# A change to a kernel

A Trainium2 kernel in Tile for eight cores. Each change is traced through the code before it is run; then its result is given, and at the end why.

## The reference

~~~python
import numpy as np
import jax
import jax.numpy as jnp
def _softmax(x, axis=-1):
    return jax.nn.softmax(x, axis=axis)
def _gelu(x):
    return jax.nn.gelu(x, approximate=True)
def _silu(x):
    return jax.nn.silu(x)
def _sigmoid(x):
    return jax.nn.sigmoid(x)
def _layernorm(x, axis=-1, eps=1e-05):
    m = jnp.mean(x, axis=axis, keepdims=True)
    v = jnp.var(x, axis=axis, keepdims=True)
    return (x - m) / jnp.sqrt(v + eps)
def _scatter_add(tgt, idx, src, axis=0):
    return tgt.at[idx].add(src)
def _segment_sum(src, seg, n):
    return jax.ops.segment_sum(src, seg, n)
kernel_name = 'mk_xattn_seq_d1_seqx_r2_d6ad87'
def setup_float32(seed: int=0):
    np.random.seed(seed)
    _w = jnp.asarray
    def _rec_inputs():
        import jax
        import jax.numpy as jnp
        _rk = jax.random.key(0)
        x = -0.000719 + 1.001 * jax.random.normal(jax.random.fold_in(_rk, 1), (4, 2048, 640), jnp.float32)
        _lenS = 2048 - jax.random.randint(jax.random.fold_in(_rk, 7), (4,), 0, max(1, 2048 // 4) + 1, jnp.int32)
        _lenS2 = 77 - jax.random.randint(jax.random.fold_in(_rk, 8), (4,), 0, max(1, 77 // 4) + 1, jnp.int32)
        _ctx_2048P = jax.random.normal(jax.random.fold_in(_rk, 11), (4, 16, 1024), jnp.float32)
        _ctx_2048c = jax.random.dirichlet(jax.random.fold_in(_rk, 511), 0.3 * jnp.ones((16,), jnp.float32), (4, 77))
        _ctx_2048t = jnp.einsum('bsk,bkd->bsd', _ctx_2048c, _ctx_2048P)
        _ctx_2048t = _ctx_2048t * jax.lax.rsqrt(jnp.mean(jnp.square(_ctx_2048t)) + 1e-12) * 0.953939
        ctx_2048 = 0.00257118 + 0.99863 * (_ctx_2048t + 0.3 * jax.random.normal(jax.random.fold_in(_rk, 611), (4, 77, 1024), jnp.float32))
        fside_S_0 = jax.random.uniform(jax.random.fold_in(_rk, 12), (2048,), jnp.float32, 0.0, 0.999706)
        return (x, ctx_2048, fside_S_0)
    x, ctx_2048, fside_S_0 = _rec_inputs()
    def _L0_xattn_setup():
        import jax, jax.numpy as jnp
        import numpy as np
        HEADS = 20
        NUM_TOKENS = 4
        IP_SCALE = 1.0
        SEM_SCALE = 0.5
        RESCALE = 1.0
        EPS = 1e-12
        def _l2norm(x, axis=-1):
            n = jnp.sqrt(jnp.sum(x * x, axis=axis, keepdims=True))
            return x / jnp.maximum(n, EPS)
        key = jax.random.key(0)
        ks = jax.random.split(key, 10)
        B, S, C = (2, 512, 640)
        T, E = (81, 1024)
        inp = {'hidden_states': jax.random.normal(ks[0], (B, S, C), jnp.float32), 'encoder_hidden_states': jax.random.normal(ks[1], (B, T, E), jnp.float32), 'spatial_mask': jax.random.uniform(ks[2], (S,), jnp.float32), 'W_q': jax.random.normal(ks[3], (C, C), jnp.float32) * C ** (-0.5), 'W_k': jax.random.normal(ks[4], (E, C), jnp.float32) * E ** (-0.5), 'W_v': jax.random.normal(ks[5], (E, C), jnp.float32) * E ** (-0.5), 'W_k_ip': jax.random.normal(ks[6], (E, C), jnp.float32) * E ** (-0.5), 'W_v_ip': jax.random.normal(ks[7], (E, C), jnp.float32) * E ** (-0.5), 'W_out': jax.random.normal(ks[8], (C, C), jnp.float32) * C ** (-0.5), 'b_out': jnp.zeros((C,), jnp.float32)}
        return inp
    _L0_xattn_all = _L0_xattn_setup()
    _L0_xattn_in = {k: v for k, v in _L0_xattn_all.items() if k in ('W_q', 'W_k', 'W_v', 'W_k_ip', 'W_v_ip', 'W_out', 'b_out')}
    del _L0_xattn_all
    return {'x': x, 'ctx_2048': ctx_2048, 'fside_S_0': fside_S_0, 'L0_xattn_W_q': _L0_xattn_in['W_q'], 'L0_xattn_W_k': _L0_xattn_in['W_k'], 'L0_xattn_W_v': _L0_xattn_in['W_v'], 'L0_xattn_W_k_ip': _L0_xattn_in['W_k_ip'], 'L0_xattn_W_v_ip': _L0_xattn_in['W_v_ip'], 'L0_xattn_W_out': _L0_xattn_in['W_out'], 'L0_xattn_b_out': _L0_xattn_in['b_out']}
def reference_float32(x, ctx_2048, fside_S_0, L0_xattn_W_q, L0_xattn_W_k, L0_xattn_W_v, L0_xattn_W_k_ip, L0_xattn_W_v_ip, L0_xattn_W_out, L0_xattn_b_out):
    import jax
    import jax.numpy as jnp
    def _L0_xattn_ref(hidden_states, encoder_hidden_states, spatial_mask, W_q, W_k, W_v, W_k_ip, W_v_ip, W_out, b_out):
        import jax, jax.numpy as jnp
        import numpy as np
        HEADS = 20
        NUM_TOKENS = 4
        IP_SCALE = 1.0
        SEM_SCALE = 0.5
        RESCALE = 1.0
        EPS = 1e-12
        def _l2norm(x, axis=-1):
            n = jnp.sqrt(jnp.sum(x * x, axis=axis, keepdims=True))
            return x / jnp.maximum(n, EPS)
        B, S, C = hidden_states.shape
        H = HEADS
        Dh = C // H
        attn_scale = Dh ** (-0.5)
        residual = hidden_states
        text_ehs = encoder_hidden_states[:, :-NUM_TOKENS]
        ip_ehs = encoder_hidden_states[:, -NUM_TOKENS:]
        def heads(x):
            return x.reshape(B, -1, H, Dh).transpose(0, 2, 1, 3)
        q = heads(hidden_states @ W_q)
        k_t = heads(text_ehs @ W_k)
        v_t = heads(text_ehs @ W_v)
        scores_t = jnp.einsum('bhsd,bhtd->bhst', q, k_t) * attn_scale
        probs_t = jax.nn.softmax(scores_t, axis=-1)
        text_out = jnp.einsum('bhst,bhtd->bhsd', probs_t, v_t)
        text_out = text_out.transpose(0, 2, 1, 3).reshape(B, S, C)
        k_ip = heads(ip_ehs @ W_k_ip)
        v_ip = heads(ip_ehs @ W_v_ip)
        attn_scores = jnp.einsum('bhsd,bhnd->bhsn', q, k_ip) * attn_scale
        qsem = jnp.einsum('bhst,bte->bhse', probs_t, text_ehs)
        qsem = _l2norm(qsem)
        ip_n = _l2norm(ip_ehs)
        sem = jnp.einsum('bhse,bne->bhsn', qsem, ip_n)
        sem = jax.lax.stop_gradient(sem)
        fused = attn_scores + SEM_SCALE * sem
        probs_ip = jax.nn.softmax(fused, axis=-1)
        probs_ip = probs_ip * spatial_mask[None, None, :, None]
        ip_out = jnp.einsum('bhsn,bhnd->bhsd', probs_ip, v_ip)
        ip_out = ip_out.transpose(0, 2, 1, 3).reshape(B, S, C)
        out = text_out + IP_SCALE * ip_out
        out = out @ W_out + b_out
        out = out + residual
        return out / RESCALE
    x = _L0_xattn_ref(x, ctx_2048, fside_S_0, L0_xattn_W_q, L0_xattn_W_k, L0_xattn_W_v, L0_xattn_W_k_ip, L0_xattn_W_v_ip, L0_xattn_W_out, L0_xattn_b_out)
    return x
_drawn_inputs = setup_float32
def setup_float32(seed=0):
    import zlib
    import numpy as np
    out = dict(_drawn_inputs(seed))
    spreads = {'L0_xattn_b_out': (0.0, 0.1)}
    factors = {}
    for name, (base, spread) in spreads.items():
        noise = np.random.default_rng([zlib.crc32(name.encode()), seed]).standard_normal(out[name].shape)
        drawn = base * np.exp(spread * noise) if base else spread * noise
        out[name] = jnp.asarray(drawn.astype(out[name].dtype))
    for name, factor in factors.items():
        out[name] = (out[name] * factor).astype(out[name].dtype)
    return out
def setup_inputs():
    return {k: jnp.asarray(v).astype(jnp.bfloat16) for k, v in setup_float32(0).items()}
def reference(**inputs):
    out = reference_float32(**{k: v.astype(jnp.float32) for k, v in inputs.items()})
    return jax.tree.map(lambda v: v.astype(jnp.bfloat16), out)
~~~

## The kernel

This version passes the check below.

~~~python
from contextlib import ExitStack
import numpy as np
import concourse.bass as bass
from concourse import mybir
from concourse.kernels.custom_comms import collective as chip_collective
from concourse.libnrt import PhysicalAddress, get_dma_mask_from_physical, logical_to_physical_core_id
BF = mybir.dt.bfloat16
F32 = mybir.dt.float32
ALU = mybir.AluOpType
ACTF = mybir.ActivationFunctionType
AX = mybir.AxisListType
H, D, C, E, T, NIP = 20, 32, 640, 1024, 73, 4
CT = T + NIP
G = 5
EPS2 = 1e-24
LNS = 2.0 ** 18
SCALE = 32 ** -0.5
ROWS = 1024
GX = T + 5
KV = GX + NIP
CHUNKS = [(0, 256), (256, 256), (512, 256), (768, 256)]
NMAX = 256
NEB = 3
Z_LO, Z_HI, Q_HI = 0.5, 2.0 ** 15, 2.0 ** 45
def input_shard_spec():
    ab = ("core_a", "core_b")
    return {
        "x": (ab, "hbm", None),
        "ctx_2048": (ab, None, None),
        "fside_S_0": ("hbm",),
    }
def kernel(tc, ins, outs):
    nc = tc.nc
    out = outs[0]
    x = ins["x"].rearrange("a s c -> (a s) c")
    ctx = ins["ctx_2048"].rearrange("a t e -> (a t) e")
    mask = ins["fside_S_0"]
    wq_d, wk_d, wv_d = ins["L0_xattn_W_q"], ins["L0_xattn_W_k"], ins["L0_xattn_W_v"]
    wki_d, wvi_d = ins["L0_xattn_W_k_ip"], ins["L0_xattn_W_v_ip"]
    wo_d, bo_d = ins["L0_xattn_W_out"], ins["L0_xattn_b_out"]
    NT = ROWS // 128
    of = out.rearrange("b s c -> (b s) c").rearrange("(r t p) c -> p r t c", r=8, p=128)
    with (
        tc.sbuf_pool(name="const", bufs=1) as cp,
        tc.sbuf_pool(name="work", bufs=2) as wp,
        tc.psum_pool(name="ps", bufs=2) as pp,
    ):
        early = ExitStack()
        ep = early.enter_context(tc.sbuf_pool(name="early", bufs=1, side="right"))
        nc.scalar.preload_act_table_set("natural_log_exp_and_others")
        xn = cp.tile([128, NT, C], BF, name="xn")
        xv = x.rearrange("(t p) c -> p t c", p=128)
        ctxn = cp.tile([CT, E], BF, name="ctxn")
        wq = cp.tile([128, 5, C], BF, name="wq")
        wk = ep.tile([128, 8, C], BF, name="wk")
        wki = ep.tile([128, 8, C], BF, name="wki")
        wv = ep.tile([128, 8, C], BF, name="wv")
        wvi = ep.tile([128, 8, C], BF, name="wvi")
        wo = cp.tile([128, 5, C], BF, name="wo")
        bb = cp.tile([128, C], BF, name="bb")
        mk = cp.tile([NT, 128], BF, name="mk")
        def wview(w):
            return w.rearrange("(k p) c -> p k c", p=128)
        T0 = CHUNKS[0][1] // 128
        XT = [(c0 // 128, (c0 + n) // 128) for c0, n in CHUNKS]
        def load_x(i):
            nc.sync.dma_start(out=xn[:, XT[i][0] : XT[i][1]], in_=xv[:, XT[i][0] : XT[i][1]])
        load_x(0)
        nc.sync.dma_start(out=ctxn[:], in_=ctx)
        nc.sync.dma_start(out=wq[:], in_=wview(wq_d))
        nc.sync.dma_start(out=wk[:, 0:4], in_=wview(wk_d)[:, 0:4])
        nc.sync.dma_start(out=wk[:, 4:8], in_=wview(wk_d)[:, 4:8])
        load_x(1)
        nc.sync.dma_start(out=mk[:], in_=mask[:].rearrange("(t p) -> t p", p=128))
        nc.sync.dma_start(out=wki[:], in_=wview(wki_d))
        load_x(2)
        nc.sync.dma_start(out=wv[:], in_=wview(wv_d))
        nc.sync.dma_start(out=wvi[:], in_=wview(wvi_d))
        for i in range(3, len(CHUNKS)):
            load_x(i)
        nc.sync.dma_start(out=wo[:], in_=wview(wo_d))
        nc.sync.dma_start(out=bb[:], in_=bo_d[:].unsqueeze(0).broadcast_to([128, C]))
        wu = cp.tile([128, 512], BF, name="wu")
        nc.vector.memset(wu[:], 0.0)
        def select(t, pattern, base, fill, op, mult=1):
            nc.gpsimd.affine_select(out=t, in_=t, pattern=pattern, compare_op=op, fill=fill, base=base, channel_multiplier=mult)
        ident = cp.tile([128, 128], BF, name="ident")
        nc.gpsimd.memset(ident[:], 0.0)
        select(ident[:], [[-1, 128]], 0, 1.0, ALU.not_equal)
        ones = cp.tile([128, T], BF, name="ones")
        nc.gpsimd.memset(ones[:], 1.0)
        pick = cp.tile([GX, 6], BF, name="pick")
        nc.gpsimd.memset(pick[:], 0.0)
        select(pick[:], [[-1, 6]], -72, 1.0, ALU.not_equal)
        nc.gpsimd.memset(pick[:, 0:1], 1.0)
        select(pick[:, 0:1], [[0, 1]], 72, 0.0, ALU.is_ge, mult=-1)
        eb = [cp.tile([128, H, NMAX], BF, name=f"eb{i}") for i in range(NEB)]
        two_ones = float(np.frombuffer(np.uint32(0x3F803F80).tobytes(), np.float32)[0])
        def ones_rows(e_):
            for g in range(G):
                nc.gpsimd.memset(e_[64:128, 4 * g : 4 * g + 4].bitcast(F32), two_ones)
        ones_rows(eb[0])
        hm = cp.tile([80, H, D], BF, name="hm")
        nc.gpsimd.memset(hm[:], 1.0)
        select(hm[:], [[-4, H], [0, D]], 0, 0.0, ALU.is_ge)
        select(hm[:], [[4, H], [0, D]], 3, 0.0, ALU.is_ge, mult=-1)
        for e_ in eb[1:]:
            ones_rows(e_)
        selrb = cp.tile([128, H, D], BF, name="selrb")
        nc.gpsimd.memset(selrb[:], 0.0)
        select(selrb[:], [[-1, H], [0, D]], -80, 1.0, ALU.not_equal)
        selrz = cp.tile([128, H, D], BF, name="selrz")
        nc.gpsimd.memset(selrz[:], 0.0)
        select(selrz[:], [[-1, H], [0, D]], 0, 1.0, ALU.not_equal)
        mkf = cp.tile([128, NT], F32, name="mkf")
        pas = [cp.tile([128, NMAX // 128, 128], BF, name=f"pa{i}") for i in range(2)]
        rzbs = [cp.tile([128, NMAX // 128, 128], BF, name=f"rzb{i}") for i in range(2)]
        for p_ in pas + rzbs:
            nc.gpsimd.memset(p_[:], 0.0)
        selm = cp.tile([128, G, T], BF, name="selm")
        nc.gpsimd.memset(selm[:], 0.0)
        for j in range(4):
            select(selm[:], [[-1, G], [0, T]], -32 * j, 1.0, ALU.not_equal)
        negm = cp.tile([128, 2, 4, 32], BF, name="negm")
        nc.gpsimd.memset(negm[:], 0.0)
        nhalf = cp.tile([128, 2 * H], F32, name="nhalf")
        nc.gpsimd.memset(nhalf[:], -0.5)
        zst = cp.tile([128, 3, len(CHUNKS)], F32, name="zst")
        safe = cp.tile([128, 4], F32, name="safe")
        safes = cp.tile([128, 8], F32, name="safes")
        onef = cp.tile([128, 1], F32, name="onef")
        nc.gpsimd.memset(onef[:], 1.0)
        bad = cp.tile([1, 1], mybir.dt.int32, name="bad")
        cT = cp.tile([128, 8, CT], BF, name="cT")
        cTv = ep.tile([128, 8, KV], BF, name="cTv")
        cTi = ep.tile([128, 8, KV], BF, name="cTi")
        nc.gpsimd.memset(cTv[:], 0.0)
        nc.gpsimd.memset(cTi[:], 0.0)
        repl = cp.tile([KV, H, NIP], BF, name="repl")
        nc.gpsimd.memset(repl[:], 0.0)
        select(repl[:], [[0, H], [-1, NIP]], -GX, 1.0, ALU.not_equal)
        cip2 = cp.tile([128, 8, NIP], BF, name="cip2")
        gx = cp.tile([128, GX], BF, name="gx")
        nc.vector.memset(gx[:], 0.0)
        nip = cp.tile([T, NIP], F32, name="nip")
        kT = cp.tile([128, G, T], BF, name="kT")
        kib = cp.tile([128, G, 4, NIP], BF, name="kib")
        vsb = cp.tile([128, C], BF, name="vsb")
        nc.vector.memset(vsb[:], 0.0)
        vall = cp.tile([KV, C], BF, name="vall")
        vib = cp.tile([128, H, D], BF, name="vib")
        nc.vector.memset(vib[:], 0.0)
        def mbank(dt=F32, n=512):
            return pp.tile([128, n], dt, name="mb", tag="m", bufs=3)
        def ctx_unit():
            pst = pp.tile([128, 8, 80], BF, name="pst", tag="m", bufs=3)
            for k in range(8):
                nc.tensor.transpose(pst[:, k, 0:CT], ctxn[:, 128 * k : 128 * k + 128], ident[0:CT, 0:CT])
            nc.vector.tensor_copy(out=cT[:], in_=pst[:, :, 0:CT])
            nc.vector.tensor_tensor(out=cip2[:], in0=cT[:, :, T:CT], in1=cT[:, :, T:CT], op=ALU.mult)
        def gram_unit():
            psg = mbank()
            for k in range(8):
                nc.tensor.matmul(psg[0:T, 0:CT], cT[:, k, 0:T], cT[:, k, :], start=(k == 0), stop=(k == 7))
            psn = mbank()
            for k in range(8):
                nc.tensor.matmul(psn[0:T, 0:NIP], ones[:, 0:T], cip2[:, k, :], start=(k == 0), stop=(k == 7))
            nc.vector.tensor_scalar(out=nip[:], in0=psn[0:T, 0:NIP], scalar1=EPS2, scalar2=None, op0=ALU.max)
            nc.scalar.activation(out=nip[:], in_=nip[:], func=ACTF.Ln, scale=LNS)
            nc.scalar.activation(out=nip[:], in_=nip[:], func=ACTF.Exp, scale=-0.5)
            nc.vector.tensor_copy(out=gx[0:T, 0:T], in_=psg[0:T, 0:T])
            nc.vector.scalar_tensor_tensor(out=gx[0:T, T:CT], in0=psg[0:T, T:CT], scalar=0.5 * LNS, in1=nip[:], op0=ALU.mult, op1=ALU.mult)
            nc.vector.memset(gx[0:T, CT:GX], 1.0)
        def k_unit():
            ps = mbank()
            for k in range(8):
                for g in range(G):
                    nc.tensor.matmul(ps[:, T * g : T * g + T], wk[:, k, 128 * g : 128 * g + 128], cT[:, k, 0:T], start=(k == 0 and g == 0), stop=(k == 7), skip_group_check=True)
            nc.vector.tensor_scalar(out=kT[:].rearrange("p g t -> p (g t)"), in0=ps[:, 0 : G * T], scalar1=SCALE, scalar2=None, op0=ALU.mult)
        def mask_unit():
            ps = mbank(BF)
            nc.tensor.transpose(ps[:, 0:NT], mk[:], ident[0:NT, 0:NT])
            nc.vector.tensor_copy(out=mkf[:], in_=ps[:, 0:NT])
        def ki_unit():
            nc.gpsimd.tensor_copy(out=cTv[:, :, 0:T], in_=cT[:, :, 0:T])
            nc.gpsimd.tensor_copy(out=cTi[:, :, GX:KV], in_=cT[:, :, T:CT])
            nc.vector.memset(kib[:], 0.0)
            ps = mbank()
            for g in range(G):
                for k in range(8):
                    nc.tensor.matmul(ps[:, 4 * g : 4 * g + 4], wki[:, k, 128 * g : 128 * g + 128], cT[:, k, T:CT], start=(k == 0), stop=(k == 7))
            psv = ps[:, 0 : 4 * G].rearrange("p (g n) -> p g n", n=NIP)
            for j in range(4):
                nc.vector.tensor_scalar(out=kib[32 * j : 32 * j + 32, :, j, :], in0=psv[32 * j : 32 * j + 32], scalar1=SCALE, scalar2=None, op0=ALU.mult)
        def v_unit(hf):
            cs = slice(320 * hf, 320 * hf + 320)
            ps2 = mbank()
            for k in range(8):
                nc.tensor.matmul(ps2[0:KV, 0:320], cTv[:, k], wv[:, k, cs], start=(k == 0), stop=False)
            for k in range(8):
                nc.tensor.matmul(ps2[0:KV, 0:320], cTi[:, k], wvi[:, k, cs], start=False, stop=(k == 7))
            nc.scalar.copy(out=vsb[0:T, cs], in_=ps2[0:T, 0:320])
            nc.vector.tensor_copy(out=vall[:, cs], in_=ps2[0:KV, 0:320])
        def vi_unit(hf):
            cs = slice(320 * hf, 320 * hf + 320)
            ps2 = mbank()
            nc.tensor.matmul(ps2[0:80, 0:320], repl[:].rearrange("p h n -> p (h n)"), vall[:, cs], start=True, stop=True)
            nc.vector.tensor_tensor(
                out=vib[0:80, 10 * hf : 10 * hf + 10],
                in0=ps2[0:80, 0:320].rearrange("p (h d) -> p h d", d=D),
                in1=hm[:, 10 * hf : 10 * hf + 10],
                op=ALU.mult,
            )
        def flag_unit():
            nc.vector.tensor_reduce(out=safe[:, 0:1], in_=zst[:, 0], axis=AX.X, op=ALU.min)
            nc.vector.tensor_reduce(out=safe[:, 1:2], in_=zst[:, 1], axis=AX.X, op=ALU.max)
            nc.vector.tensor_reduce(out=safe[:, 2:3], in_=zst[:, 2], axis=AX.X, op=ALU.max)
            nc.vector.tensor_scalar(out=safe[:, 0:1], in0=safe[:, 0:1], scalar1=Z_LO, scalar2=None, op0=ALU.is_ge)
            nc.vector.scalar_tensor_tensor(out=safe[:, 0:1], in0=safe[:, 1:2], scalar=Z_HI, in1=safe[:, 0:1], op0=ALU.is_le, op1=ALU.mult)
            nc.vector.scalar_tensor_tensor(out=safe[:, 3:4], in0=safe[:, 2:3], scalar=Q_HI, in1=safe[:, 0:1], op0=ALU.is_le, op1=ALU.mult)
        def flag_send():
            cc = late_s["cc"]
            cc.remote_dma_broadcast_einops(safes[:], safe[:, 3:4], remote_sem=cc.sems[NT], repeat="R p f -> S p (R f)")
        def flag_recv():
            cc = late_s["cc"]
            cc.wait_inc(cc.sems[NT], 16, acquire=[safes[:]])
            ps = mbank()
            nc.tensor.matmul(ps[0:1, 0:8], onef[:], safes[:], start=True, stop=True)
            tot = wp.tile([1, 1], F32, name="tot", bufs=1)
            nc.vector.tensor_reduce(out=tot[:], in_=ps[0:1, 0:8], axis=AX.X, op=ALU.add)
            nc.vector.tensor_scalar(out=bad[:], in0=tot[:], scalar1=1024.0, scalar2=None, op0=ALU.not_equal)
        NCH = len(CHUNKS)
        S = [dict() for _ in range(NCH)]
        def x_unit(ci, c):
            t0, n = CHUNKS[ci]
            if c == 0:
                S[ci]["xT"] = wp.tile([128, 5, NMAX], BF, name="xT", bufs=1)
                S[ci]["qT"] = wp.tile([128, 5, NMAX], BF, name="qT")
            xT = S[ci]["xT"]
            ps = mbank(BF)
            for t in range(n // 128):
                nc.tensor.transpose(ps[:, 128 * t : 128 * t + 128], xn[:, t0 // 128 + t, 128 * c : 128 * c + 128], ident[:])
            if ci == 0 and c % 2:
                nc.vector.tensor_copy(out=xT[:, c, 0:n], in_=ps[:, 0:n])
            else:
                nc.scalar.copy(out=xT[:, c, 0:n], in_=ps[:, 0:n])
        def q_unit(ci, g):
            t0, n = CHUNKS[ci]
            ps = mbank()
            for k in range(5):
                nc.tensor.matmul(ps[:, 0:n], wq[:, k, 128 * g : 128 * g + 128], S[ci]["xT"][:, k, 0:n], start=(k == 0), stop=(k == 4))
            nc.scalar.copy(out=S[ci]["qT"][:, g, 0:n], in_=ps[:, 0:n])
        def e_score(ci, g):
            t0, n = CHUNKS[ci]
            tiles = [pp.tile([128, 512], F32, name="pss", tag="sg", bufs=4) for _ in range(4)]
            for j in range(4):
                r = slice(32 * j, 32 * j + 32)
                nc.tensor.matmul(tiles[j][0:T, 0:n], kT[r, g], S[ci]["qT"][r, g, 0:n], start=True, stop=True)
            for j in range(4):
                nc.scalar.activation(out=eb[ci % NEB][0:T, 4 * g + j, 0:n], in_=tiles[j][0:T, 0:n], func=ACTF.Exp)
        def e_gram(ci, g):
            t0, n = CHUNKS[ci]
            e = eb[ci % NEB]
            w = wp.tile([GX, 4, NMAX], BF, name="w", bufs=2)
            S[ci]["w", g] = w
            for j in range(4):
                h = 4 * g + j
                pg = pp.tile([128, 512], F32, name="pge", tag="sg", bufs=4)
                nc.tensor.matmul(pg[0:GX, 0:n], gx[:], e[:, h, 0:n], start=True, stop=True)
                nc.vector.tensor_tensor(out=w[:, j, 0:n], in0=pg[0:GX, 0:n], in1=e[0:GX, h, 0:n], op=ALU.mult)
        def e_pick(ci, g):
            t0, n = CHUNKS[ci]
            tt = n // 128
            if g == 0:
                S[ci]["pw"] = pp.tile([128, 512], F32, name="pw", tag="wo", bufs=1)
            pwv = S[ci]["pw"][:, 0 : tt * 120].rearrange("p (t h s) -> p t h s", t=tt, h=H)
            w = S[ci].pop(("w", g))
            for j in range(4):
                for t in range(tt):
                    nc.tensor.matmul(pwv[:, t, 4 * g + j], w[:, j, 128 * t : 128 * t + 128], pick[:], start=True, stop=True)
        def ip_pool_units(ci):
            t0, n = CHUNKS[ci]
            tt = n // 128
            tt0 = t0 // 128
            th = tt * H
            d = {}
            bc = [128, th, NIP]
            def sm(name, *shape):
                return wp.tile([128, 4 * H, *shape], F32, name=name)[:, 0:th]
            def th2(a):
                return a.rearrange("p (t h) -> p t h", h=H)
            fast = ci == NCH - 1
            gp = nc.vector if fast else nc.gpsimd
            def c1():
                d["ws"] = ws = wp.tile([128, 4 * H, 6], F32, name="ws")
                nc.scalar.copy(out=ws[:, 0:th], in_=S[ci]["pw"][:, 0 : th * 6].rearrange("p (m s) -> p m s", s=6))
                d["q"], d["ec"], d["z"] = ws[:, 0:th, 0], ws[:, 0:th, 1:5], ws[:, 0:th, 5]
                d["z2"] = sm("z2")
                if fast:
                    gp.scalar_tensor_tensor(out=d["z2"], in0=d["z"], scalar=EPS2, in1=d["z"], op0=ALU.mult, op1=ALU.mult)
                else:
                    nc.scalar.activation(out=d["z2"], in_=d["z"], func=ACTF.Square, scale=EPS2 ** 0.5)
                nc.vector.tensor_tensor(out=d["z2"], in0=d["z2"], in1=d["q"], op=ALU.max)
                psi = mbank()
                for t in range(tt):
                    for g in range(G):
                        nc.tensor.matmul(
                            psi[:, 80 * t + 16 * g : 80 * t + 16 * g + 16],
                            S[ci]["qT"][:, g, 128 * t : 128 * t + 128],
                            kib[:, g].rearrange("p j n -> p (j n)"),
                            start=True, stop=True,
                        )
                d["fi"] = sm("fi", NIP)
                nc.scalar.copy(out=d["fi"], in_=psi[:, 0 : th * NIP].rearrange("p (m n) -> p m n", n=NIP))
            def c2():
                nc.scalar.activation(out=d["z2"], in_=d["z2"], func=ACTF.Ln, scale=LNS)
                nc.scalar.activation(out=d["z2"], in_=d["z2"], func=ACTF.Exp, scale=-0.5)
                d["fv"] = fv = sm("fu", NIP)
                gp.tensor_tensor(out=fv, in0=d["ec"], in1=d["z2"].unsqueeze(2).to_broadcast(bc), op=ALU.mult)
                gp.tensor_tensor(out=fv, in0=d["fi"], in1=fv, op=ALU.add)
                d["lz"] = sm("lz")
                nc.scalar.activation(out=d["lz"], in_=d["z"], func=ACTF.Ln)
                rz = rzbs[ci % 2]
                d["rz"] = rz
                nc.scalar.activation(out=rz[:, 0:tt, 0:H], in_=th2(d["lz"]), func=ACTF.Exp, scale=-1.0)
            def c3():
                pz = mbank(BF)
                for t in range(tt):
                    nc.tensor.transpose(pz[:, 128 * t : 128 * t + 128], d["rz"][:, t], ident[:])
                rzs = wp.tile([128, NMAX], BF, name="rzs")
                nc.scalar.copy(out=rzs[:, 0:n], in_=pz[:, 0:n])
                S[ci]["rzs"] = rzs
                S[ci]["rb"] = wp.tile([128, G, NMAX], BF, name="rball")
            def c4():
                fv = d["fv"]
                d["m2"], d["rs"] = sm("m2", 2), sm("rs")
                nc.vector.tensor_reduce(out=d["rs"], in_=fv, axis=AX.X, op=ALU.max)
                gp.tensor_tensor(out=fv, in0=fv, in1=d["rs"].unsqueeze(2).to_broadcast(bc), op=ALU.subtract)
            def c5():
                fv, rs, m2 = d["fv"], d["rs"], d["m2"]
                nc.scalar.activation(out=fv, in_=fv, func=ACTF.Exp)
                if fast:
                    gp.tensor_reduce(out=rs, in_=fv, axis=AX.X, op=ALU.add)
                else:
                    gp.tensor_tensor(out=m2, in0=fv[:, :, 0:2], in1=fv[:, :, 2:4], op=ALU.add)
                    gp.tensor_tensor(out=rs, in0=m2[:, :, 0], in1=m2[:, :, 1], op=ALU.add)
            def c6():
                rs = d["rs"]
                nc.scalar.activation(out=rs, in_=rs, func=ACTF.Ln)
                gp.tensor_tensor(out=rs, in0=d["lz"], in1=rs, op=ALU.subtract)
            def c7():
                fv, rs = d["fv"], d["rs"]
                nc.scalar.activation(out=rs, in_=rs, func=ACTF.Exp)
                gp.tensor_tensor(
                    out=th2(rs), in0=th2(rs),
                    in1=mkf[:, tt0 : tt0 + tt].unsqueeze(2).to_broadcast([128, tt, H]), op=ALU.mult)
                d["pa"] = pa = pas[ci % 2]
                gp.tensor_tensor(
                    out=pa[:, 0:tt, 0:80].rearrange("p t (h n) -> p t h n", n=NIP),
                    in0=fv.rearrange("p (t h) n -> p t h n", h=H),
                    in1=th2(rs).unsqueeze(3).to_broadcast([128, tt, H, NIP]),
                    op=ALU.mult)
            def c8():
                pt_ = mbank(BF)
                for t in range(tt):
                    nc.tensor.transpose(pt_[:, 128 * t : 128 * t + 128], d["pa"][:, t], ident[:])
                pt = wp.tile([128, NMAX], BF, name="pt")
                nc.scalar.copy(out=pt[:, 0:n], in_=pt_[:, 0:n])
                S[ci]["pt"] = pt
            def cz():
                ws = d["ws"]
                nc.vector.tensor_reduce(out=zst[:, 0, ci : ci + 1], in_=ws[:, 0:th, 5], axis=AX.X, op=ALU.min)
                nc.vector.tensor_reduce(out=zst[:, 1, ci : ci + 1], in_=ws[:, 0:th, 5], axis=AX.X, op=ALU.max)
                nc.vector.tensor_reduce(out=zst[:, 2, ci : ci + 1], in_=ws[:, 0:th, 0], axis=AX.X, op=ALU.max)
            return [c1, c2, c3, c4, c5, c6, c7, c8, cz]
        def r_unit(ci, g):
            t0, n = CHUNKS[ci]
            pr = mbank()
            nc.tensor.matmul(pr[:, 0:n], selrz[:, 4 * g : 4 * g + 4].rearrange("p h d -> p (h d)"), S[ci]["rzs"][:, 0:n], start=True, stop=True)
            nc.scalar.copy(out=S[ci]["rb"][:, g, 0:n], in_=pr[:, 0:n])
        def a_mid_unit(ci, g):
            t0, n = CHUNKS[ci]
            if g == 0:
                S[ci]["aT"] = wp.tile([128, G, NMAX], BF, name="aT")
            pv = mbank()
            nc.tensor.matmul(pv[:, 0:n], vib[:, 4 * g : 4 * g + 4].rearrange("p h d -> p (h d)"), S[ci]["pt"][:, 0:n], start=True, stop=False, skip_group_check=True)
            for j in range(4):
                h = 4 * g + j
                nc.tensor.matmul(pv[32 * j : 32 * j + 32, 0:n], vsb[:, 32 * h : 32 * h + 32], eb[ci % NEB][:, h, 0:n], start=False, stop=(j == 3), skip_group_check=True)
            nc.vector.tensor_tensor(out=S[ci]["aT"][:, g, 0:n], in0=pv[:, 0:n], in1=S[ci]["rb"][:, g, 0:n], op=ALU.mult)
        obs = {}
        def o_unit(ci, t, hf):
            t0, n = CHUNKS[ci]
            ti = t0 // 128 + t
            if hf == 0:
                ob = wp.tile([128, C], BF, name="ob", bufs=4)
                xb = wp.tile([128, C], F32, name="xb", bufs=2)
                nc.gpsimd.tensor_tensor(out=xb[:], in0=xn[:, ti], in1=bb[:], op=ALU.add)
                obs[ti] = ob, xb
            ob, xb = obs[ti]
            ps = mbank()
            cs = slice(320 * hf, 320 * hf + 320)
            aT = S[ci]["aT"]
            for k in range(5):
                nc.tensor.matmul(ps[:, 0:320], aT[:, k, 128 * t : 128 * t + 128], wo[:, k, cs], start=(k == 0), stop=(k == 4))
            nc.vector.tensor_tensor(out=ob[:, cs], in0=ps[:, 0:320], in1=xb[:, cs], op=ALU.add)
            if hf == 1:
                send(ti, ob)
        late_s = {}
        def send(ti, ob):
            everys, cc = late_s["everys"], late_s["cc"]
            ev = everys[ti]
            for arm in tc.SwitchCoreId([mybir.EngineType.Pool, mybir.EngineType.SP], n=256):
                me = arm.logical % 8
                root = arm.logical - me
                dst = logical_to_physical_core_id(root, arm.node_id_4, trn_type="TRN2")
                if me == 0:
                    if ti == 0:
                        cc.wait_entry_barrier(synchronizes=[everys[0][:]])
                    inc = 0
                    for r in range(1, 8):
                        p2 = logical_to_physical_core_id(root + r, arm.node_id_4, trn_type="TRN2")
                        inc += bin(get_dma_mask_from_physical(p2, dst)).count("1")
                    nc.sync.dma_start(out=of[:, 0, ti, :], in_=ob[:])
                    cc.wait_inc(cc.sems[ti], inc, acquire=[ev[:]])
                    nc.sync.dma_start(out=of[:, 1:8, ti, :], in_=ev[:])
                else:
                    pa_ = PhysicalAddress.from_phys(dst, node_id=arm.node_id_4)
                    cc.remote_dma(
                        ev[:, me - 1, :], ob[:], remote_sem=cc.sems[ti], pid=pa_.pnc, routing_id=pa_.rid,
                        dma_engine_mask=get_dma_mask_from_physical(arm.pa.phys, dst),
                    )
        NS = 256
        def exact_chunk(c0, mine):
            t0, tt = c0, NS // 128
            th = tt * H
            e = eb[0]
            xT = wp.tile([128, 5, NMAX], BF, name="xT", bufs=1)
            qT = wp.tile([128, 5, NMAX], BF, name="qT")
            for c in range(5):
                ps = mbank(BF)
                for t in range(tt):
                    nc.tensor.transpose(ps[:, 128 * t : 128 * t + 128], xn[:, t0 // 128 + t, 128 * c : 128 * c + 128], ident[:])
                nc.scalar.copy(out=xT[:, c, 0:NS], in_=ps[:, 0:NS])
            for g in range(G):
                ps = mbank()
                for k in range(5):
                    nc.tensor.matmul(ps[:, 0:NS], wq[:, k, 128 * g : 128 * g + 128], xT[:, k, 0:NS], start=(k == 0), stop=(k == 4))
                nc.scalar.copy(out=qT[:, g, 0:NS], in_=ps[:, 0:NS])
            for t in range(tt):
                for j in range(4):
                    ps = mbank()
                    for g in range(G):
                        nc.tensor.matmul(
                            ps[:, T * g : T * g + T], qT[32 * j : 32 * j + 32, g, 128 * t : 128 * t + 128], kT[32 * j : 32 * j + 32, g],
                            start=True, stop=True)
                    nc.vector.tensor_reduce(
                        out=negm[:, t, j, 0:G], in_=ps[:, 0 : G * T].rearrange("p (g t) -> p g t", t=T),
                        axis=AX.X, op=ALU.max, negate=True)
            ps = mbank(BF)
            for t in range(tt):
                nc.tensor.transpose(ps[:, 128 * t : 128 * t + 128], negm[:, t].rearrange("p j s -> p (j s)"), ident[:])
            mT = wp.tile([128, NS], BF, name="mT", bufs=1)
            nc.vector.tensor_copy(out=mT[:], in_=ps[:, 0:NS])
            pw = pp.tile([128, 512], F32, name="pw", tag="wo", bufs=1)
            pwv = pw[:, 0 : tt * 120].rearrange("p (t h s) -> p t h s", t=tt, h=H)
            for h in range(H):
                g, r = h // 4, slice(32 * (h % 4), 32 * (h % 4) + 32)
                ps = mbank()
                nc.tensor.matmul(ps[0:T, 0:NS], kT[r, g], qT[r, g, 0:NS], start=True, stop=False)
                nc.tensor.matmul(ps[0:T, 0:NS], selm[r, g], mT[r, 0:NS], start=False, stop=True)
                nc.scalar.activation(out=e[0:T, h, 0:NS], in_=ps[0:T, 0:NS], func=ACTF.Exp)
                pg = pp.tile([128, 512], F32, name="pge", tag="sg", bufs=4)
                nc.tensor.matmul(pg[0:GX, 0:NS], gx[:], e[:, h, 0:NS], start=True, stop=True)
                w = wp.tile([GX, 4, NMAX], BF, name="w", bufs=2)[:, 0]
                nc.vector.tensor_tensor(out=w[:, 0:NS], in0=pg[0:GX, 0:NS], in1=e[0:GX, h, 0:NS], op=ALU.mult)
                for t in range(tt):
                    nc.tensor.matmul(pwv[:, t, h], w[:, 128 * t : 128 * t + 128], pick[:], start=True, stop=True)
            ws = wp.tile([128, 4 * H, 6], F32, name="ws")
            nc.scalar.copy(out=ws[:, 0:th], in_=pw[:, 0 : th * 6].rearrange("p (m s) -> p m s", s=6))
            q_, ec, z = ws[:, 0:th, 0], ws[:, 0:th, 1:5], ws[:, 0:th, 5]
            psi = mbank()
            for t in range(tt):
                for g in range(G):
                    nc.tensor.matmul(
                        psi[:, 80 * t + 16 * g : 80 * t + 16 * g + 16], qT[:, g, 128 * t : 128 * t + 128],
                        kib[:, g].rearrange("p j n -> p (j n)"), start=True, stop=True)
            pa = pas[0]
            z2 = wp.tile([128, 4 * H], F32, name="z2")[:, 0:th]
            zm = wp.tile([128, 4 * H], F32, name="zm")[:, 0:th]
            rs = wp.tile([128, 4 * H], F32, name="rs")[:, 0:th]
            fv = wp.tile([128, 4 * H, NIP], F32, name="fu")[:, 0:th]
            bc = [128, th, NIP]
            nc.vector.tensor_tensor(out=z2, in0=z, in1=z, op=ALU.mult)
            nc.vector.scalar_tensor_tensor(out=z2, in0=z2, scalar=EPS2, in1=q_, op0=ALU.mult, op1=ALU.max)
            nc.gpsimd.tensor_tensor(out=z2, in0=z2, in1=nhalf[:, 0:th], op=ALU.pow)
            nc.vector.tensor_scalar(out=z2, in0=z2, scalar1=LNS ** -0.5, scalar2=None, op0=ALU.mult)
            nc.vector.tensor_tensor(
                out=zm.rearrange("p (t h) -> p t h", h=H), in0=z.rearrange("p (t h) -> p t h", h=H),
                in1=mkf[:, t0 // 128 : t0 // 128 + tt].unsqueeze(2).to_broadcast([128, tt, H]), op=ALU.mult)
            nc.vector.reciprocal(out=rs, in_=z)
            nc.vector.tensor_copy(out=pa[:, 0:tt, 80:100], in_=rs.rearrange("p (t h) -> p t h", h=H))
            nc.vector.tensor_tensor(out=fv, in0=ec, in1=z2.unsqueeze(2).to_broadcast(bc), op=ALU.mult)
            nc.vector.tensor_tensor(out=fv, in0=psi[:, 0 : th * NIP].rearrange("p (m n) -> p m n", n=NIP), in1=fv, op=ALU.add)
            nc.vector.tensor_reduce(out=rs, in_=fv, axis=AX.X, op=ALU.max)
            nc.vector.tensor_tensor(out=fv, in0=fv, in1=rs.unsqueeze(2).to_broadcast(bc), op=ALU.subtract)
            nc.scalar.activation(out=fv, in_=fv, func=ACTF.Exp)
            nc.vector.tensor_reduce(out=rs, in_=fv, axis=AX.X, op=ALU.add)
            nc.vector.reciprocal(out=rs, in_=rs)
            nc.vector.tensor_tensor(out=rs, in0=rs, in1=zm, op=ALU.mult)
            nc.vector.tensor_tensor(
                out=pa[:, 0:tt, 0:80].rearrange("p t (h n) -> p t h n", n=NIP), in0=fv.rearrange("p (t h) n -> p t h n", h=H),
                in1=rs.rearrange("p (t h) -> p t h", h=H).unsqueeze(3).to_broadcast([128, tt, H, NIP]), op=ALU.mult)
            pt_ = mbank(BF)
            for t in range(tt):
                nc.tensor.transpose(pt_[:, 128 * t : 128 * t + 128], pa[:, t], ident[:])
            pt = wp.tile([128, NMAX], BF, name="pt")
            nc.scalar.copy(out=pt[:, 0:NS], in_=pt_[:, 0:NS])
            aT = wp.tile([128, G, NMAX], BF, name="aT")
            for g in range(G):
                pr = mbank()
                nc.tensor.matmul(pr[:, 0:NS], selrb[:, 4 * g : 4 * g + 4].rearrange("p h d -> p (h d)"), pt[:, 0:NS], start=True, stop=True)
                pv = mbank()
                nc.tensor.matmul(pv[:, 0:NS], vib[:, 4 * g : 4 * g + 4].rearrange("p h d -> p (h d)"), pt[:, 0:NS], start=True, stop=False, skip_group_check=True)
                for j in range(4):
                    h = 4 * g + j
                    nc.tensor.matmul(pv[32 * j : 32 * j + 32, 0:NS], vsb[:, 32 * h : 32 * h + 32], e[:, h, 0:NS], start=False, stop=(j == 3), skip_group_check=True)
                rb = wp.tile([128, NMAX], BF, name="rb")
                nc.scalar.copy(out=rb[:, 0:NS], in_=pr[:, 0:NS])
                nc.vector.tensor_tensor(out=aT[:, g, 0:NS], in0=pv[:, 0:NS], in1=rb[:, 0:NS], op=ALU.mult)
            for t in range(tt):
                ti = t0 // 128 + t
                ob = wp.tile([128, C], BF, name="ob", bufs=4)
                xb = wp.tile([128, C], F32, name="xb", bufs=2)
                nc.vector.tensor_tensor(out=xb[:], in0=xn[:, ti], in1=bb[:], op=ALU.add)
                for hf in range(2):
                    ps = mbank()
                    cs = slice(320 * hf, 320 * hf + 320)
                    for k in range(5):
                        nc.tensor.matmul(ps[:, 0:320], aT[:, k, 128 * t : 128 * t + 128], wo[:, k, cs], start=(k == 0), stop=(k == 4))
                    nc.vector.tensor_tensor(out=ob[:, cs], in0=ps[:, 0:320], in1=xb[:, cs], op=ALU.add)
                nc.sync.dma_start(out=mine[128 * ti : 128 * ti + 128], in_=ob[:])
        mine_d = nc.dram_tensor("mine_d", [ROWS, C], BF)
        all_d = nc.dram_tensor("all_d", [8 * ROWS, C], BF)
        def exact():
            for c0 in range(0, ROWS, NS):
                exact_chunk(c0, mine_d)
            chip_collective(tc, "AllGather", ALU.bypass, [list(range(8))], [mine_d[:]], [all_d[:]])
            nc.sync.dma_start(out=out.rearrange("b s c -> (b s) c"), in_=all_d[:])
        def P(cost, f, *a):
            return cost, lambda: f(*a)
        CYC = 1 / 1950.0
        def x_fill(ci):
            return [P(CHUNKS[ci][1] * CYC, x_unit, ci, c) for c in range(5)]
        def q_fill(ci):
            return [P(5 * CHUNKS[ci][1] * CYC, q_unit, ci, g) for g in range(G)]
        def a_fill(ci):
            return [P(2 * CHUNKS[ci][1] * CYC + 0.25, a_mid_unit, ci, g) for g in range(G)]
        def r_fill(ci):
            return [P(CHUNKS[ci][1] * CYC, r_unit, ci, g) for g in range(G)]
        def o_fill(ci):
            return [P(5 * 320 * CYC, o_unit, ci, t, hf) for t in range(CHUNKS[ci][1] // 128) for hf in range(2)]
        def weave(chain, work, gap):
            res, work = [], list(work)
            for u in chain:
                res.append(P(0.1, u))
                acc = 0.0
                while work and acc < gap:
                    acc += work[0][0]
                    res.append(work.pop(0))
            return res + work
        ET = mybir.EngineType
        with ExitStack() as late, tc.manual_schedule(engines={ET.PE, ET.Activation, ET.DVE}):
            pwu = mbank()
            for _ in range(7):
                nc.tensor.matmul(pwu[:], wu[:, 0:128], wu[:], start=True, stop=True)
            for c in range(5):
                x_unit(0, c)
            ctx_unit()
            gram_unit()
            for g in range(G):
                q_unit(0, g)
            k_unit()
            def go_late():
                early.close()
                lp = late.enter_context(tc.sbuf_pool(name="late", bufs=1, side="right"))
                late_s["everys"] = everys = [lp.tile([128, 7, C], BF, name=f"every{t}") for t in range(NT)]
                late_s["cc"] = late.enter_context(
                    tc.collective(replica_groups=[list(range(8))], shared_outs=[ev[:] for ev in everys] + [safes[:]], sems=NT + 1))
            fills = []
            for ci in range(NCH):
                fl = x_fill(ci + 1) + q_fill(ci + 1) if ci + 1 < NCH else []
                if ci == 0:
                    fl += [P(0.1, mask_unit), P(1.3, ki_unit)]
                if ci == 1:
                    fl += [P(2.6, v_unit, 0), P(2.6, v_unit, 1), P(0.2, vi_unit, 0), P(0.2, vi_unit, 1), P(0, go_late)]
                if ci >= 2:
                    old = r_fill(ci - 2) + a_fill(ci - 2) + o_fill(ci - 2)
                    fl = [u for pair in zip(fl, old) for u in pair] + old[len(fl):] + fl[len(old):]
                fills.append(fl)
            CHAIN_AT = {1: 0, 2: 1, 3: 2, 4: 3, 5: 4, 6: 5, 7: 6, 9: 7, 8: 8}
            prev = None
            for ci in range(NCH):
                fl = fills[ci]
                ch = ip_pool_units(ci - 1) if ci else None
                total = sum(c for c, _ in fl)
                done = 0.0
                def run(pos):
                    nonlocal done
                    if ch and pos in CHAIN_AT:
                        ch[CHAIN_AT[pos]]()
                    while fl and done + fl[0][0] / 2 <= total * (pos + 1) / 10:
                        c, f = fl.pop(0)
                        f()
                        done += c
                for g in range(G):
                    e_score(ci, g)
                    if prev:
                        e_pick(*prev)
                    prev = ci, g
                    run(2 * g)
                    e_gram(ci, g)
                    run(2 * g + 1)
                for _, f in fl:
                    f()
            e_pick(*prev)
            last = NCH - 1
            held = r_fill(last - 1) + a_fill(last - 1) + o_fill(last - 1)
            for _, f in weave(ip_pool_units(last), held, 0.6):
                f()
            for g in range(G):
                r_unit(last, g)
            flag_unit()
            flag_send()
            for g in range(G):
                a_mid_unit(last, g)
            for t in range(CHUNKS[last][1] // 128):
                for hf in range(2):
                    o_unit(last, t, hf)
            flag_recv()
        rv = nc.values_load(bad[:], min_val=0, max_val=1)
        with tc.If(rv > 0):
            exact()
~~~

## The check

Each version is built for the chip and then run in the instruction-level simulator with its race detector on. The run must end, and the outputs must be finite and agree with the reference within bounds. A version can fail by a data race, a semaphore race, a deadlock, NaN or inf, wrong values, a read of memory that it has not written, or a refusal by the build. The simulator fills memory that was never written with NaN and refuses most reads of bytes that still belong to an earlier tile. Tile gives a tile its slot at its first write; tiles of one tag take their slots in the order in which the code first writes them, while other ready work may be reordered; a deadlock over slots is found when the kernel is built.

## Change 1, to the kernel above

~~~diff
--- before.py
+++ after.py
@@ -231,25 +231,40 @@
             nc.vector.tensor_scalar(out=bad[:], in0=tot[:], scalar1=1024.0, scalar2=None, op0=ALU.not_equal)
         NCH = len(CHUNKS)
         S = [dict() for _ in range(NCH)]
-        def x_unit(ci, c):
-            t0, n = CHUNKS[ci]
-            if c == 0:
+        def x_unit(ci, u):
+            t0, n = CHUNKS[ci]
+            if u == 0:
                 S[ci]["xT"] = wp.tile([128, 5, NMAX], BF, name="xT", bufs=1)
                 S[ci]["qT"] = wp.tile([128, 5, NMAX], BF, name="qT")
-            xT = S[ci]["xT"]
-            ps = mbank(BF)
-            for t in range(n // 128):
-                nc.tensor.transpose(ps[:, 128 * t : 128 * t + 128], xn[:, t0 // 128 + t, 128 * c : 128 * c + 128], ident[:])
-            if ci == 0 and c % 2:
-                nc.vector.tensor_copy(out=xT[:, c, 0:n], in_=ps[:, 0:n])
+            cs = (0, 1, 2) if u == 0 else (3, 4)
+            ps = mbank(BF, 1024)
+            for i, c in enumerate(cs):
+                for t in range(n // 128):
+                    nc.tensor.transpose(ps[:, n * i + 128 * t : n * i + 128 * t + 128], xn[:, t0 // 128 + t, 128 * c : 128 * c + 128], ident[:])
+            dst = S[ci]["xT"][:, cs[0] : cs[-1] + 1, 0:n]
+            src = ps[:, 0 : n * len(cs)].rearrange("p (c n) -> p c n", n=n)
+            if ci == 0 and u:
+                nc.vector.tensor_copy(out=dst, in_=src)
             else:
-                nc.scalar.copy(out=xT[:, c, 0:n], in_=ps[:, 0:n])
+                nc.scalar.copy(out=dst, in_=src)
+        def pair_bank(ci, key, g):
+            if g % 2 == 0:
+                S[ci][key] = mbank()
+            n = CHUNKS[ci][1]
+            return S[ci][key][:, n * (g % 2) : n * (g % 2) + n]
+        def pair_done(ci, key, g):
+            if g % 2 == 0 and g < G - 1:
+                return None
+            n = CHUNKS[ci][1]
+            g0 = g - g % 2
+            return slice(g0, g + 1), S[ci].pop(key)[:, 0 : n * (g - g0 + 1)].rearrange("p (g n) -> p g n", n=n)
         def q_unit(ci, g):
             t0, n = CHUNKS[ci]
-            ps = mbank()
+            ps = pair_bank(ci, "psq", g)
             for k in range(5):
-                nc.tensor.matmul(ps[:, 0:n], wq[:, k, 128 * g : 128 * g + 128], S[ci]["xT"][:, k, 0:n], start=(k == 0), stop=(k == 4))
-            nc.scalar.copy(out=S[ci]["qT"][:, g, 0:n], in_=ps[:, 0:n])
+                nc.tensor.matmul(ps, wq[:, k, 128 * g : 128 * g + 128], S[ci]["xT"][:, k, 0:n], start=(k == 0), stop=(k == 4))
+            if done := pair_done(ci, "psq", g):
+                nc.scalar.copy(out=S[ci]["qT"][:, done[0], 0:n], in_=done[1])
         def e_score(ci, g):
             t0, n = CHUNKS[ci]
             tiles = [pp.tile([128, 512], F32, name="pss", tag="sg", bufs=4) for _ in range(4)]
@@ -375,19 +390,27 @@
             return [c1, c2, c3, c4, c5, c6, c7, c8, cz]
         def r_unit(ci, g):
             t0, n = CHUNKS[ci]
-            pr = mbank()
-            nc.tensor.matmul(pr[:, 0:n], selrz[:, 4 * g : 4 * g + 4].rearrange("p h d -> p (h d)"), S[ci]["rzs"][:, 0:n], start=True, stop=True)
-            nc.scalar.copy(out=S[ci]["rb"][:, g, 0:n], in_=pr[:, 0:n])
-        def a_mid_unit(ci, g):
-            t0, n = CHUNKS[ci]
-            if g == 0:
+            pr = pair_bank(ci, "psr", g)
+            nc.tensor.matmul(pr, selrz[:, 4 * g : 4 * g + 4].rearrange("p h d -> p (h d)"), S[ci]["rzs"][:, 0:n], start=True, stop=True)
+            if done := pair_done(ci, "psr", g):
+                nc.scalar.copy(out=S[ci]["rb"][:, done[0], 0:n], in_=done[1])
+        def a_unit(ci, u):
+            t0, n = CHUNKS[ci]
+            if u == 0:
                 S[ci]["aT"] = wp.tile([128, G, NMAX], BF, name="aT")
+            gs = range(2 * u, min(2 * u + 2, G))
             pv = mbank()
-            nc.tensor.matmul(pv[:, 0:n], vib[:, 4 * g : 4 * g + 4].rearrange("p h d -> p (h d)"), S[ci]["pt"][:, 0:n], start=True, stop=False, skip_group_check=True)
-            for j in range(4):
-                h = 4 * g + j
-                nc.tensor.matmul(pv[32 * j : 32 * j + 32, 0:n], vsb[:, 32 * h : 32 * h + 32], eb[ci % NEB][:, h, 0:n], start=False, stop=(j == 3), skip_group_check=True)
-            nc.vector.tensor_tensor(out=S[ci]["aT"][:, g, 0:n], in0=pv[:, 0:n], in1=S[ci]["rb"][:, g, 0:n], op=ALU.mult)
+            e = eb[ci % NEB]
+            for i, g in enumerate(gs):
+                nc.tensor.matmul(pv[:, n * i : n * i + n], vib[:, 4 * g : 4 * g + 4].rearrange("p h d -> p (h d)"), S[ci]["pt"][:, 0:n], start=(i == 0), stop=False, skip_group_check=True)
+            for i, g in enumerate(gs):
+                for j in range(4):
+                    h = 4 * g + j
+                    nc.tensor.matmul(pv[32 * j : 32 * j + 32, n * i : n * i + n], vsb[:, 32 * h : 32 * h + 32], e[:, h, 0:n], start=False, stop=(j == 3), skip_group_check=True)
+            sl = slice(gs[0], gs[-1] + 1)
+            nc.vector.tensor_tensor(
+                out=S[ci]["aT"][:, sl, 0:n], in0=pv[:, 0 : n * len(gs)].rearrange("p (g n) -> p g n", n=n),
+                in1=S[ci]["rb"][:, sl, 0:n], op=ALU.mult)
         obs = {}
         def o_unit(ci, t, hf):
             t0, n = CHUNKS[ci]
@@ -551,13 +574,16 @@
             return cost, lambda: f(*a)
         CYC = 1 / 1950.0
         def x_fill(ci):
-            return [P(CHUNKS[ci][1] * CYC, x_unit, ci, c) for c in range(5)]
+            return [P(2.5 * CHUNKS[ci][1] * CYC + 0.2, x_unit, ci, u) for u in range(2)]
         def q_fill(ci):
             return [P(5 * CHUNKS[ci][1] * CYC, q_unit, ci, g) for g in range(G)]
+        def r_fill(ci):
+            def two(gs):
+                for g in gs:
+                    r_unit(ci, g)
+            return [P(0.4, two, gs) for gs in ((0, 1), (2, 3), (4,))]
         def a_fill(ci):
-            return [P(2 * CHUNKS[ci][1] * CYC + 0.25, a_mid_unit, ci, g) for g in range(G)]
-        def r_fill(ci):
-            return [P(CHUNKS[ci][1] * CYC, r_unit, ci, g) for g in range(G)]
+            return [P(3 * CHUNKS[ci][1] * CYC + 0.25, a_unit, ci, u) for u in range(3)]
         def o_fill(ci):
             return [P(5 * 320 * CYC, o_unit, ci, t, hf) for t in range(CHUNKS[ci][1] // 128) for hf in range(2)]
         def weave(chain, work, gap):
@@ -574,8 +600,8 @@
             pwu = mbank()
             for _ in range(7):
                 nc.tensor.matmul(pwu[:], wu[:, 0:128], wu[:], start=True, stop=True)
-            for c in range(5):
-                x_unit(0, c)
+            for u in range(2):
+                x_unit(0, u)
             ctx_unit()
             gram_unit()
             for g in range(G):
@@ -605,35 +631,46 @@
                 ch = ip_pool_units(ci - 1) if ci else None
                 total = sum(c for c, _ in fl)
                 done = 0.0
-                def run(pos):
+                def take(pos):
                     nonlocal done
-                    if ch and pos in CHAIN_AT:
-                        ch[CHAIN_AT[pos]]()
+                    res = []
                     while fl and done + fl[0][0] / 2 <= total * (pos + 1) / 10:
                         c, f = fl.pop(0)
+                        res.append(f)
+                        done += c
+                    return res
+                for g in range(G):
+                    fa, fb = take(2 * g), take(2 * g + 1)
+                    e_score(ci, g)
+                    for i, f in enumerate(fa[:1]):
                         f()
-                        done += c
-                for g in range(G):
-                    e_score(ci, g)
                     if prev:
                         e_pick(*prev)
                     prev = ci, g
-                    run(2 * g)
+                    if ch and 2 * g in CHAIN_AT:
+                        ch[CHAIN_AT[2 * g]]()
+                    for f in fa[1:]:
+                        f()
                     e_gram(ci, g)
-                    run(2 * g + 1)
+                    if ch and 2 * g + 1 in CHAIN_AT:
+                        ch[CHAIN_AT[2 * g + 1]]()
+                    for f in fb:
+                        f()
                 for _, f in fl:
                     f()
             e_pick(*prev)
             last = NCH - 1
             held = r_fill(last - 1) + a_fill(last - 1) + o_fill(last - 1)
-            for _, f in weave(ip_pool_units(last), held, 0.6):
+            ch = ip_pool_units(last)
+            ch[2:4] = [ch[3], ch[2]]
+            for _, f in weave(ch, held, 0.6):
                 f()
-            for g in range(G):
-                r_unit(last, g)
+            for _, f in r_fill(last):
+                f()
             flag_unit()
             flag_send()
-            for g in range(G):
-                a_mid_unit(last, g)
+            for u in range(3):
+                a_unit(last, u)
             for t in range(CHUNKS[last][1] // 128):
                 for hf in range(2):
                     o_unit(last, t, hf)
~~~

### Trace

1. The hunks in order.
   - `x_unit(ci, u)`: five transposes-and-copies become two units of 3 and 2 column blocks in one `mbank(BF, 1024)` (tag "m"), copied to `xT`.
   - `pair_bank`/`pair_done`: new helpers that hold one "m" bank under `S[ci][key]` over two values of `g`.
   - `q_unit`, `r_unit`: use the pair, with one copy per pair into `qT` or `rb`.
   - `a_mid_unit` becomes `a_unit(ci, u)`: up to two groups in one bank, one DVE multiply into `aT`.
   - `x_fill`, `r_fill`, `a_fill`: new costs and counts.
   - The prologue calls `x_unit(0, u)` twice.
   - The main loop: `run` becomes `take`; the first fill goes ahead of `e_pick`.
   - The tail: c3 and c4 swap for the last chunk, `r_fill(last)` replaces a loop, and `a_unit` runs three times.

2. `x_unit` extents. `mbank(BF, 1024)` takes 2048 bytes per partition, exactly one bank, and tag "m" keeps 3 slots. With sg 4 and wo 1 the pool stays at 8 banks. For u=0, i=2, t=1 the slice is 512+128 to 768; for u=1 the last slice ends at 512. `src` reads 768 or 512 columns, all written. `dst` is `xT[:, 0:3]` then `xT[:, 3:5]`, so all five blocks exist before `q_unit` reads k=0..4. The PSUM output of each transpose is bf16 from bf16 in even, aligned runs, so each element lands in place. Nothing accumulates there, so cleared bits are harmless.

3. `q_unit` pairs by hand.
   - g=0: new bank, columns 0:256, no copy. g=1: columns 256:512, then the slice is 0:2 and the copy covers 512 columns.
   - g=2,3 repeat this. g=4 allocates, writes 0:256, `pair_done` passes its early return because g == G-1, and the slice is 4:5 with 256 columns.
   - Does `start=True` of g=1 harm g=0? The Trainium skill's PSUM page says first_mm clears bits over the bank and leaves the data. Group g=0 had its last matmul before that, so nothing further accumulates into it.
   - ACT reads the bank only after both groups, through the tile's dependency, so no PE write runs beside that read.

4. Can a held `psq` bank exhaust tag "m" (3 slots)? In ci=2 the zip of 7 new and 10 old fills gives x0 r0 x1 r1 q0 r2 q1 a0 q2 a1 q3 a2 q4 o0, then o1..o3. Between q0 and q1 stands r2 (one bank, g=4 only); between q2 and q3 stands a1 (one bank). A chain step may come between as well, but only c1, c3 and c8 take an "m" bank, at positions 1, 3 and 9. At most one of those falls into a gap that spans about one position.
   So at most two tiles are allocated while one is held, and each of the two is drained by its own unit. Even with strict rotation the held slot is wanted again only after the second half of the pair and its copy have been issued. In ci=0 and ci=1 the q fills are adjacent. `psr` pairs lie inside one `two(gs)` call, with nothing between. The three slots suffice.

5. `a_unit` accumulation. For i=0 the vib matmul has start=True over 128 partitions, which clears the bits of the whole bank in all quadrants and sets columns 0:256. For i=1 start=False meets clear bits in columns 256:512 and overwrites. Then each vsb matmul, start=False, adds on quadrant j of columns already set. TensorE matmuls complete in program order by the skill, so the clear precedes every addition. No second start occurs in the bank. For u=2, gs=(4,), so the slice is 4:5 and 256 columns. All matmuls carry `skip_group_check=True`. The DVE multiply has one PSUM input (`pv`) and one SBUF input, both with shape 128 x len(gs) x 256.

6. Order of fills against their producers. `a_unit(ci, 0)` reads `rb[:, 0:2]` from r0; a1 needs r1 and a2 needs r2; all are earlier in the list. `rb` and `rzs` of chunk ci-2 were created by c3 during chunk ci-1, and `pt` at position 9 there. The next chunk's versions take the second of two slots. `eb[(ci-2) % 3]` is rewritten only by `e_score(ci+1, ...)`, after `a_unit(ci-2)` has been issued in chunk ci.

7. Does moving `take` ahead of the chain make `qT` wait for a later reader? `qT` has 2 slots; the slot for chunk ci+1 belongs to ci-1, whose last reader is psi in c1 at position 1. The first write is the copy after q1.
   - ci=1: total is 1.056+3.282+5.6 = 9.94. `take(0)` admits x0 (0.264) and x1 (0.792), and refuses q0 (1.384 > 0.994). `take(1)` admits q0 (1.384) and refuses q1 (2.04 > 1.99). q0 comes after c1.
   - ci=2: total is 10.75. `take(0)` admits x0 and r0, and refuses x1 (1.19 > 1.075).
   - ci=3 has no q.
   The reader is therefore always issued before the new first write.

8. `pw` has one slot. `e_pick(ci, 0)` writes the new one at g=1; c1 reads the old one after `e_gram(ci, 0)`, earlier, and the last `e_pick(ci-1, 4)` is at g=0, before c1. `w` with 2 slots: `e_pick` of the previous group still precedes the next `e_gram`. The sg order of score tiles then gram tiles is unchanged; `fa[0]` between them uses only tag "m". Leftover fills are still run after the g loop, and `go_late` keeps its place behind both `vi_unit` calls.

9. Tail. The list becomes c1, c2, c4, c3, c5 onward. c4 needs `fv` from c2; c3 needs `rz` from c2; neither needs the other. c5 reads the `rs` and `m2` that c4 made. `rb` and `rzs` for the last chunk exist before `r_fill(last)`, and cz runs before `flag_unit`. Held work reads chunk 2's `pt`, `rzs` and `eb[2]`, all live. `exact_chunk` uses its own code and none of the renamed units.

10. The riskiest new access is the second vib matmul without start; it closes on `start=(i == 0)`, issued first over all four quadrants of the bank. The held pair banks come next and close on the count in step 4. No fault was found on the printed lines, so the forecast is a pass; the remaining doubt is over the builder's slot handling in the interleaved order.

Verdict before the run: it passes the check (chance of passing: 88 in 100).

### Result

The version passed the check.

## Why change 1 passed

A near version gave wrong values:

~~~text
AssertionError: relative error 2.178594e-01 > 2e-2
assert 0.21785939480404234 < 0.02
~~~

From that version to this one:

~~~diff
--- before.py
+++ after.py
@@ -403,5 +403,5 @@
             e = eb[ci % NEB]
             for i, g in enumerate(gs):
-                nc.tensor.matmul(pv[:, n * i : n * i + n], vib[:, 4 * g : 4 * g + 4].rearrange("p h d -> p (h d)"), S[ci]["pt"][:, 0:n], start=True, stop=False, skip_group_check=True)
+                nc.tensor.matmul(pv[:, n * i : n * i + n], vib[:, 4 * g : 4 * g + 4].rearrange("p h d -> p (h d)"), S[ci]["pt"][:, 0:n], start=(i == 0), stop=False, skip_group_check=True)
             for i, g in enumerate(gs):
                 for j in range(4):
~~~

The riskiest place is `a_unit`, which puts two groups into one PSUM bank. For u=0 and u=1, columns 0:256 hold one group and 256:512 the next, and both vib matmuls are issued before any vsb matmul.

The rule comes from the Trainium skill's PSUM page: a matmul with `first_mm` clears the written-bits of the whole 2 KiB bank in the quadrants it writes, and leaves the data. A later matmul without it overwrites where the bit is clear and adds where it is set.

The line that keeps it right is `start=(i == 0)`. The first vib matmul clears the bank, the second finds its columns clear and overwrites them, and every vsb matmul then adds onto set bits.

The near version had `start=True` in both. Its second vib matmul cleared the bits of columns 0:256, so the vsb matmuls of i=0 replaced the vib partial sum. The image-prompt term was lost for groups 0 and 2, heads 0-3 and 8-11; groups 1, 3 and 4 kept it. That fits finite wrong values, "relative error 2.178594e-01 > 2e-2". Only this argument differs between the two versions, so the run ties the message to it. `skip_group_check=True` stands on these matmuls in both versions.

On a chip. No chip run of this version is shown, and a pass in the simulator leaves that open.

The trace in hindsight. The forecast was right. Step 5 decided it: one clear over all four quadrants, then overwrite, then adds.

Step 6 is false in "rewritten only by": `exact_chunk` also writes `e = eb[0]`, after the main schedule and under `tc.If(rv > 0)`, so the ordering found there stands. Step 9 is false in "c5 reads the `rs` and `m2` that c4 made": the last chunk has `fast` true, so c5 writes `rs` by `tensor_reduce` over `fv` and does no arithmetic on `m2`.

The costs and limits in step 7 recount correctly, as does the fill order in step 4. The pass settles the doubt in step 10 over slot handling, for the build.

To carry over. When a change packs two accumulation groups into one PSUM bank on the same quadrants and keeps both open, check that only the first matmul issued there carries `start`, and that the second group has its own columns.
